# A change to a kernel

A Trainium2 kernel in raw Bass for eight cores. Each change is traced through the code before it is run; then its result is given, and at the end why.

## The inputs

From the reference program:

~~~python
kernel_name = 'mk_recurrent_d1_jaxref_2048_8c30a0'
def setup_inputs(seed: int = 0):
    np.random.seed(seed)
    _w = jnp.asarray
    def _L0_attn_setup():
        import jax, jax.numpy as jnp
        import numpy as np
        B, S, H, D = (2, 4096, 16, 128)
        HID = H * D
        C = 128
        EPS = 1e-06
        key = jax.random.key(seed)
        ks = jax.random.split(key, 9)
        sc = 0.02
        w = lambda k: jax.random.normal(k, (HID, HID), jnp.float32) * sc
        return {'x': jax.random.normal(ks[0], (B, S, HID), jnp.float32), 'Wq': w(ks[1]), 'bq': jnp.zeros((HID,), jnp.float32), 'Wk': w(ks[2]), 'bk': jnp.zeros((HID,), jnp.float32), 'Wv': w(ks[3]), 'bv': jnp.zeros((HID,), jnp.float32), 'Wo': w(ks[4]), 'bo': jnp.zeros((HID,), jnp.float32)}
    _L0_attn_in = _L0_attn_setup()
    def _L0_ffn_setup():
        import jax, jax.numpy as jnp
        import numpy as np
        EPS = 1e-05
        key = jax.random.key(seed)
        k1, k2 = jax.random.split(key)
        B, S, D_IN, D_OUT = (8, 2048, 2048, 2048)
        x = jax.random.normal(k1, (B, S, D_IN), dtype=jnp.float32)
        W = jax.random.normal(k2, (D_IN, D_OUT), dtype=jnp.float32)
        ln_w = jnp.ones((D_IN,), dtype=jnp.float32)
        ln_b = jnp.zeros((D_IN,), dtype=jnp.float32)
        return {'x': x, 'W': W, 'ln_w': ln_w, 'ln_b': ln_b}
    _L0_ffn_in = _L0_ffn_setup()
    _d = {
        "L0_attn_x": _L0_attn_in["x"],
        "L0_attn_Wq": _L0_attn_in["Wq"],
        "L0_attn_bq": _L0_attn_in["bq"],
        "L0_attn_Wk": _L0_attn_in["Wk"],
        "L0_attn_bk": _L0_attn_in["bk"],
        "L0_attn_Wv": _L0_attn_in["Wv"],
        "L0_attn_bv": _L0_attn_in["bv"],
        "L0_attn_Wo": _L0_attn_in["Wo"],
        "L0_attn_bo": _L0_attn_in["bo"],
        "L0_ffn_W": _L0_ffn_in["W"],
        "L0_ffn_ln_w": _L0_ffn_in["ln_w"],
        "L0_ffn_ln_b": _L0_ffn_in["ln_b"],
    }
    _x0 = _d["L0_attn_x"]
    _d["L0_attn_x"] = jax.random.normal(jax.random.fold_in(jax.random.key(seed), 1), (8, 4096, 2048), dtype=_x0.dtype)
    del _x0
    return _d
~~~

## The kernel

This version passes the check below. Parts that the changes do not touch are left out, as marked.

~~~python
import numpy as np
import ml_dtypes
from contextlib import ExitStack
import concourse.bass as bass
import concourse.mybir as mybir
from concourse.bass_utils import run_bass_kernel_spmd
F32 = mybir.dt.float32
BF16 = mybir.dt.bfloat16
AF = mybir.ActivationFunctionType
ALU = mybir.AluOpType
AX = mybir.AxisListType.X
S = 4096
D = 2048
H = 16
T = 1024
NP = S // T
NT = D // 128
MT = T // 128
EPS_LN = 1e-5
EPS_AT = 1e-6
N_CORES = 8
NG = 160
QK0 = 32
# ... lines 24 to 37 stand in the diff
        turn.append(("g", g))
# ... lines 39 to 46 stand in the diff
TURN = turn_of_banks()
PLACE = {what: k for k, what in enumerate(TURN)}
def unit(p, h, s):
    return (p * H + h) * 2 + s
def slot_units(t):
    hh, r = divmod(t, 4)
# ... lines 53 to 61 left out
def build_nc():
    nc = bass.Bass("TRN2", target_bir_lowering=False, dynamic_dma_scratch_size=8192)
    x_in = nc.dram_tensor("x", [S, D], F32, kind="ExternalInput")
# ... lines 65 to 74 left out
    lnb_in = nc.dram_tensor("lnb", [128, NT], F32, kind="ExternalInput")
    identb_in = nc.dram_tensor("identb", [128, 128], BF16, kind="ExternalInput")
    maskb_in = nc.dram_tensor("maskb", [128, 128], BF16, kind="ExternalInput")
    wscf = nc.dram_tensor("wscf", [4, 128, 8192], BF16, kind="Internal")
    with ExitStack() as ctx:
        e_ = ctx.enter_context
        def sb(name, shape, dt, cx=None):
            return (cx or ctx).enter_context(nc.sbuf_tensor(name, shape, dt))
        ring = [sb(f"ring{i}", [128, 8192], BF16) for i in range(3)]
        state = sb("state", [128, D], F32)
        c_b = sb("c_b", [128, D], F32)
        sg = [sb(f"sg{i}", [128, 512], BF16) for i in range(8)]
        brow = [sb(f"brow{i}", [128, 512], F32) for i in range(2)]
        xy = [sb(f"xy{i}", [128, 512], F32) for i in range(4)]
        identb = sb("identb_s", [128, 128], BF16)
        maskb = sb("maskb_s", [128, 128], BF16)
        ones_b = sb("ones_b", [128, 128], BF16)
        ones_f = sb("ones_f", [128, 128], F32)
        bq = sb("bq", [128, NT], F32)
# ... lines 94 to 101 stand in the diff
        lst = [sb(f"lst{i}", [128, 4], F32) for i in range(2)]
        r2 = sb("r2", [128, 2 * MT], F32)
        eps_ln = sb("eps_ln", [128, 1], F32)
# ... lines 105 to 111 left out
        with ExitStack() as cx:
            tf = [sb(f"tf{i}", [128, 512], F32, cx) for i in range(2)]
            to = [sb(f"to{i}", [128, 512], F32, cx) for i in range(2)]
            with ExitStack() as cy:
                qh = [sb(f"qh{i}", [128, T], BF16, cy) for i in range(2)]
                kh = [sb(f"kh{i}", [128, T], BF16, cy) for i in range(2)]
# ... lines 118 to 124 left out
            with ExitStack() as cy:
                xln = [sb(f"xln{i}", [128, D], F32, cy) for i in range(2)]
                xn = [sb(f"xn{i}", [128, D], BF16, cy) for i in range(2)]
                big = [sb(f"big{i}", [128, NT * T], BF16, cy) for i in range(2)]
                with ExitStack() as cz:
                    stg = [sb(f"stg{i}", [128, D], F32, cz) for i in range(2)]
                    tern = [sb(f"tern{i}", [128, D], BF16, cz) for i in range(4)]
# ... lines 132 to 148 stand in the diff
        s_br = [sem(f"br{i}") for i in range(2)]
        s_stg = [sem(f"stg{i}") for i in range(2)]
# ... lines 151 to 157 stand in the diff
        s_kv = sem("kv")
        s_z = sem("z")
        s_out = sem("out")
        s_aseq = sem("aseq")
        s_evq = sem("evq")
# ... lines 163 to 175 stand in the diff
        s_vev = sem("vev")
        s_fev = sem("fev")
        s_oev = sem("oev")
        s_yd = sem("yd")
# ... lines 180 to 186 left out
        s_nrm = sem("nrm")
        s_bn = sem("bn")
        s_xn = sem("xn")
# ... lines 190 to 196 stand in the diff
            return big[(2 * p + 1) % 3]
        def blocks(ap):
            return ap.rearrange("p (j c) -> p j c", c=128)
# ... lines 200 to 213 stand in the diff
                        "p (i t) -> p i t", t=T)[:, :, m * 128:(m + 1) * 128],
                    in_=xn[g % 2][:, :]).then_inc(s_xt[g % 2], 16)
            def load_bias(p, e):
                k = p * 8 + e
                if 2 <= e < 6:
                    sync.wait_ge(s_vev, p * 32 + (e - 1) * 8)
                elif e >= 6:
                    sync.wait_ge(s_oev, p * 32 + (e - 5) * 8)
                elif p > 0:
                    sync.wait_ge(s_oev, (p - 1) * 32 + (e + 3) * 8)
                src = (bv_in, bo_in)[e // 4]
                n = e % 4
                sync.dma_start(
                    out=brow[k % 2][:, :],
                    in_=src[0:1, n * 512:(n + 1) * 512].broadcast_to([128, 512])
                    ).then_inc(s_br[k % 2], 16)
            def load_piece(a, second):
                n, q = divmod(a, 4)
                k = a + 16 * second
                if second:
                    if a < 2:
# ... lines 235 to 242 stand in the diff
            def store_piece(b):
                n, q = divmod(b, 4)
                sync.wait_ge(s_wp, b + 1)
                sync.dma_start(out=wscf[n, :, q * D:(q + 1) * D],
                               in_=wpr[b % 2][:, 0:D]).then_inc(s_wst[b % 2], 16)
            def load_xr(p, n, m):
# ... lines 249 to 315 stand in the diff
                p, ci = divmod(c, NCHUNK)
                sl = c % 3
                if c >= 3:
                    gpsimd.wait_ge(s_mm, 8 * (c - 2))
                if ci < 4:
                    src = wv_in[ci, :, :]
                elif ci < 12:
                    src = wqk_in[ci - 4, :, :]
                elif ci % 2 == 0:
                    n = (ci - 12) // 2
                    src = wscf[n, :, :]
                    if p == 0:
                        gpsimd.wait_ge(s_wst[0], 16 * (2 * n + 2))
                        gpsimd.wait_ge(s_wst[1], 16 * (2 * n + 2))
                else:
                    src = wo_in[(ci - 12) // 2, :, :]
# ... lines 332 to 335 left out
            def store_y(k):
                pn, m = divmod(k, 8)
                p, n = divmod(pn, 4)
                g = p * MT + m
                gpsimd.wait_ge(s_yd, k + 1)
# ... lines 341 to 357 stand in the diff
        @block.scalar
        def _(scalar):
            chain = 0
            def chained(i):
                nonlocal chain
                chain += 1
                i.then_inc(s_aseq, 1)
                scalar.wait_ge(s_aseq, chain)
            def ln_rs(g):
                i = g % 2
                p, m = divmod(g, MT)
                r2c = (p % 2) * MT + m
                scalar.wait_ge(s_bn, g + 1)
                chained(scalar.activation(lst[i][:, 0:1], mv[i][:, 1:2], AF.Ln,
                                          bias=eps_ln[:, :]))
                scalar.activation(lst[i][:, 1:2], lst[i][:, 0:1], AF.Exp, scale=-0.5)
                chained(scalar.activation(lst[i][:, 2:3], lst[i][:, 0:1], AF.Exp,
                                          scale=-1.0))
                chained(scalar.activation(lst[i][:, 3:4], mv[i][:, 1:2], AF.Ln,
                                          bias=eps_ln[:, :], scale=lst[i][:, 2:3]))
                scalar.activation(r2[:, r2c:r2c + 1], lst[i][:, 3:4], AF.Exp,
                                  scale=-0.5).then_inc(s_r, 1)
            def evict_qk(p, t):
                h, r = divmod(t, 4)
                j = p * 64 + t
                b = (bq, bk)[r // 2]
                scalar.wait_ge(s_mm, p * NG + QK0 + t + 1)
                bank = pj[PLACE["g", p * NG + QK0 + t] % 4]
                if j >= 2:
                    scalar.wait_ge(s_kq, j - 1)
                if p > 0 and t < 2:
                    scalar.wait_ge(s_yd, p * 32)
                scalar.activation(ee[j % 2][:, :], bank[:, :], AF.Exp,
                                  bias=b[:, h:h + 1])
                scalar.activation(er[j % 2][:, :], bank[:, :], AF.Relu,
                                  bias=b[:, h:h + 1]).then_inc(s_evq, 1)
            def recip_z(u):
                scalar.wait_ge(s_z, u + 1)
                if u > 0:
                    scalar.wait_ge(s_nrm, u)
# ... lines 398 to 402 left out
            def state_first(u, h):
                if u % 2 == 1:
                    scalar.wait_ge(s_st, u)
                elif u >= 32:
# ... lines 407 to 409 left out
                scalar.copy(kvb[u % 2][:, 0:128], state[:, h * 128:(h + 1) * 128]
                            ).then_inc(s_s0, 1)
            def state_rest(u):
                scalar.wait_ge(s_ch, u + 1)
                scalar.copy(kvb[u % 2][:, 128:512], ch[:, :]).then_inc(s_s13, 1)
            def attention(p, t):
                z, a, kv = slot_units(t)
                if z:
                    recip_z(unit(p, *z))
                if a:
# ... lines 420 to 425 stand in the diff
                                  accum_out=wstat[:, a:a + 1]).then_inc(s_abs, 1)
            def weigh_piece(b):
                q = b % 4
                scalar.wait_ge(s_ter, b + 1)
                for i in range(4):
                    k = q * 4 + i
                    last = scalar.activation(
                        wpr[b % 2][:, i * 512:(i + 1) * 512],
# ... lines 434 to 485 stand in the diff
            def chained(i):
                nonlocal chain
                chain += 1
                i.then_inc(s_vseq, 1)
# ... lines 490 to 507 stand in the diff
                k = p * 8 + n
                vector.wait_ge(s_mm, p * NG + n * 8 + m + 1)
                if m == 0:
                    vector.wait_ge(s_br[k % 2], 16 * (k // 2 + 1))
                c0 = m * D + n * 512
                vector.tensor_tensor(vbuf(p)[:, c0:c0 + 512],
                                     pj[PLACE["g", p * NG + n * 8 + m] % 4][:, :],
                                     brow[k % 2][:, :], ALU.add).then_inc(s_vev, 1)
            def finish_qk(p, t):
                h, r = divmod(t, 4)
# ... lines 518 to 526 left out
                vector.scalar_tensor_tensor(
                    dst[:, s * 512:(s + 1) * 512], ee[j % 2][:, :], 1.0,
                    er[j % 2][:, :], ALU.min, ALU.add).then_inc(s_kq, 1)
# ... lines 530 to 535 left out
            def mask(u):
# ... lines 537 to 539 left out
                vector.tensor_tensor(
                    blocks(am[u % 2][:, :]), blocks(pa[:, :]),
                    maskb[:, :].unsqueeze(1).broadcast_to([128, 4, 128]),
                    ALU.mult).then_inc(s_am, 1)
            def sum_k(u, p, h, s):
# ... lines 545 to 548 left out
                vector.tensor_tensor_scan(cum[:, :], k, k, kc[:, h:h + 1],
                                          ALU.add, ALU.bypass).then_inc(s_scan, 1)
# ... lines 551 to 558 left out
            def states(u, h):
# ... lines 560 to 568 left out
                vector.tensor_tensor(ch[:, 256:384], ch[:, 128:256], kv[:, 256:384],
                                     ALU.add).then_inc(s_ch, 1)
# ... lines 571 to 574 left out
            def normalise(u, p, h, s):
                vector.wait_ge(s_out, u + 1)
                vector.wait_ge(s_rz, u + 1)
                vector.tensor_tensor(
                    bass.AP(vbuf(p), s * 4 * D + h * 128,
                            [[NT * T, 128], [D, 4], [1, 128]]),
                    blocks(po[:, :]), blocks(rz[:, :]), ALU.mult).then_inc(s_nrm, 1)
            def attention(p, t):
                z, a, kv = slot_units(t)
                if a:
                    u = unit(p, *a)
                    k_tokens(u)
                    mask(u)
                    sum_k(u, p, *a)
                if z:
                    normalise(unit(p, *z), p, *z)
                if kv:
                    u = unit(p, *kv)
                    states(u, kv[0])
                    q_sum_k(u, *kv)
# ... lines 595 to 597 left out
            def threshold_out():
                tot = pj[PLACE["scale", 0] % 4]
                vector.wait_ge(s_scl, 1)
                vector.tensor_scalar(thr[:, 0:1], tot[:, 0:1], 0.5 / (D * D), None,
                                     ALU.mult)
                vector.tensor_scalar(thr[:, 1:2], tot[:, 0:1], -0.5 / (D * D), None,
                                     ALU.mult).then_inc(s_thr, 1)
            def ternary(b):
                n, q = divmod(b, 4)
                k = 16 + b
# ... lines 608 to 614 stand in the diff
                vector.scalar_tensor_tensor(
                    tern[q][:, :], stg[k % 2][:, :], thr[:, 0:1], tern[q][:, :],
                    ALU.is_gt, ALU.subtract).then_inc(s_ter, 1)
            def evict_f(p, n, m):
                j = (p * 4 + n) * 8 + m
                i = FO0 + n * 16 + m
                vector.wait_ge(s_mm, p * NG + i + 1)
                if j >= 2:
                    vector.wait_ge(s_silu, j - 1)
                if p == 0 and m == 0:
                    vector.wait_ge(s_cb, n + 1)
                r2c = (p % 2) * MT + m
                vector.scalar_tensor_tensor(
                    tf[j % 2][:, :], pj[PLACE["g", p * NG + i] % 4][:, :], r2[:, r2c:r2c + 1],
                    c_b[:, n * 512:(n + 1) * 512], ALU.mult, ALU.add
                    ).then_inc(s_fev, 1)
            def evict_o(p, n, m):
# ... lines 632 to 634 left out
                vector.wait_ge(s_mm, p * NG + i + 1)
                if m == 0:
                    vector.wait_ge(s_br[k % 2], 16 * (k // 2 + 1))
                if j >= 2:
                    vector.wait_ge(s_yd, j - 1)
                vector.tensor_tensor(to[j % 2][:, :],
                                     pj[PLACE["g", p * NG + i] % 4][:, :],
                                     brow[k % 2][:, :], ALU.add).then_inc(s_oev, 1)
                vector.wait_ge(s_oev, j + 1)
                vector.wait_ge(s_silu, j + 1)
                chained(vector.tensor_tensor(to[j % 2][:, :], to[j % 2][:, :],
                                             sg[m][:, :], ALU.mult))
                vector.wait_ge(s_xr[j % 4], 16 * (j // 4 + 1))
                vector.tensor_tensor(xy[j % 4][:, :], to[j % 2][:, :], xy[j % 4][:, :],
                                     ALU.add).then_inc(s_yd, 1)
            vector.memset(eps_ln[:, :], EPS_LN)
            vector.memset(eps_at[:, :], EPS_AT)
            vector.memset(ones_b[:, :], 1.0)
# ... lines 653 to 684 stand in the diff
                        if t == SCALE_SLOT:
# ... lines 686 to 704 stand in the diff
                k = PLACE[what]
                if k >= 4:
# ... lines 707 to 714 stand in the diff
                        p, i = divmod(n, NG)
                        if i < QK0:
                            tensor.wait_ge(s_vev, p * 32 + i + 1)
                        elif i < FO0:
                            tensor.wait_ge(s_evq, p * 64 + i - QK0 + 1)
                        elif (i - FO0) % 16 < 8:
                            tensor.wait_ge(
                                s_fev, p * 32 + (i - FO0) // 16 * 8 + i % 8 + 1)
                        else:
                            tensor.wait_ge(
                                s_oev, p * 32 + (i - FO0) // 16 * 8 + i % 8 + 1)
                return pj[k % 4]
            def wait_chunk(c, j):
                tensor.wait_ge(s_w[c % 3][j], 16 * (c // 3 + 1))
            def rows(p, i, c, src, m):
                bank = take_bank(("g", p * NG + i))
                for k in range(NT):
                    if i % 8 == 0 and k % 4 == 0:
                        wait_chunk(c, k // 4)
                    last = tensor.matmul(
                        bank[:, :], src(k, m), ring[c % 3][:, k * 512:(k + 1) * 512],
                        start=(k == 0), stop=(k == NT - 1))
                last.then_inc(s_mm, 1)
            def columns(p, h, r, c):
                bank = take_bank(("g", p * NG + QK0 + h * 4 + r))
# ... lines 740 to 742 left out
                for k in range(NT):
                    if h % 2 == 0 and r % 2 == 0 and k % 8 == 0:
                        wait_chunk(c, r + k // 8)
                    last = tensor.matmul(
# ... lines 747 to 750 left out
                last.then_inc(s_mm, 1)
            def scores(u, p, h, s):
# ... lines 753 to 756 left out
                for j in range(4):
                    c0 = s * 512 + j * 128
                    last = tensor.transpose(pxt[u % 2][:, j * 128:(j + 1) * 128],
                                            k[:, c0:c0 + 128], identb[:, :])
                last.then_inc(s_kt, 1)
                if u > 0:
                    tensor.wait_ge(s_am, u)
                for j in range(4):
                    c0 = s * 512 + j * 128
                    last = tensor.matmul(pa[:, j * 128:(j + 1) * 128],
                                         k[:, c0:c0 + 128], q[:, c0:c0 + 128],
                                         start=True, stop=True)
                last.then_inc(s_a, 1)
            def outer(u, p, h, s):
                tensor.wait_ge(s_kft, u + 1)
                for j in range(4):
                    v0 = (s * 4 + j) * D + h * 128
                    last = tensor.matmul(px[u % 2][:, j * 128:(j + 1) * 128],
# ... lines 775 to 777 left out
                last.then_inc(s_kv, 1)
            def outputs(u, p, h, s):
# ... lines 780 to 787 left out
                if u > 0:
                    tensor.wait_ge(s_nrm, u)
                for j in range(4):
                    c0 = s * 512 + j * 128
                    v0 = (s * 4 + j) * D + h * 128
                    tensor.matmul(po[:, j * 128:(j + 1) * 128],
                                  kvb[u % 2][:, j * 128:(j + 1) * 128],
                                  q[:, c0:c0 + 128], start=True, stop=False)
                    last = tensor.matmul(po[:, j * 128:(j + 1) * 128],
# ... lines 797 to 799 left out
                last.then_inc(s_out, 1)
            def attention(p, t):
                z, a, kv = slot_units(t)
                if z:
                    outputs(unit(p, *z), p, *z)
                if a:
                    scores(unit(p, *a), p, *a)
                if kv:
                    outer(unit(p, *kv), p, *kv)
            def ternary(t):
                if t == SCALE_SLOT:
                    bank = take_bank(("scale", 0))
# ... lines 812 to 835 stand in the diff
                    return xbuf(p)[:, c0:c0 + 128]
# ... lines 837 to 866 stand in the diff
    if "nc" not in _NC_CACHE:
        _NC_CACHE["nc"] = build_nc()
    return _NC_CACHE["nc"]
def kernel(L0_attn_x, L0_attn_Wq, L0_attn_bq, L0_attn_Wk, L0_attn_bk,
# ... lines 871 to 874 left out
    def colmajor16(v):
        return np.ascontiguousarray(
            np.asarray(v, dtype=np.float32).reshape(NT, 128).T)
    def tiles(w, width):
        w = np.asarray(w, dtype=np.float32).reshape(NT, 128, D // width, width)
        return np.ascontiguousarray(w.transpose(2, 1, 0, 3)).reshape(
            D // width, 128, NT * width)
# ... lines 882 to 906 left out
~~~

## The check

Each version is built for the chip and then run in the instruction-level simulator with its race detector on. The run must end, and the outputs must be finite and agree with the reference within bounds. A version can fail by a data race, a semaphore race, a deadlock, NaN or inf, wrong values, a read of memory that it has not written, or a refusal by the build. The simulator fills memory that was never written with NaN and refuses most reads of bytes that still belong to an earlier tile.

## Change 1, to the kernel above

~~~diff
--- before.py
+++ after.py
@@ -24,14 +24,23 @@
 FO0 = 96
 NCHUNK = 20
 LAST_SLOT = 68
-SCALE_SLOT = 15
+SCALE_SLOT = 20
 def tern_slot(b):
-    return 17 + (11 * b) // 4
-def c_slot(n):
-    return tern_slot(4 * n + 3) + 2
+    return 22 + (19 * b) // 4
 TERN_AT = {tern_slot(b): b for b in range(16)}
-C_AT = {c_slot(n): n for n in range(4)}
-B_AT = {c_slot(n) + 1: n for n in range(4)}
+B_AT = {tern_slot(4 * n + 3) + 3: n for n in range(4)}
+def abs_step(a):
+    return 17 + 2 * a if a < 7 else QK0 + 2 * (a - 7) + 1
+ABS_AT = {abs_step(a): a for a in range(16)}
+def ln_step(p, m):
+    if p == 0:
+        return FO0 + 16 * (2 + m // 4) + 2 + 4 * (m % 4)
+    return FO0 + 16 * (m // 2) + 8 + 4 * (m % 2)
+LN_AT = [{ln_step(p, m): (p + 1) * MT + m for m in range(MT)} if p + 1 < NP else {}
+         for p in range(NP)]
+def of_fo(i):
+    n, m = divmod(i - FO0, 16)
+    return n, m % 8, m >= 8
 def turn_of_banks():
     turn = []
     for g in range(NP * NG):
@@ -39,8 +48,6 @@
         t = g - QK0
         if t == SCALE_SLOT:
             turn.append(("scale", 0))
-        if t in C_AT:
-            turn.append(("c", C_AT[t]))
         if t in B_AT:
             turn.append(("b", B_AT[t]))
     return turn
@@ -94,8 +101,6 @@
         bk = sb("bk", [128, NT], F32)
         lnw = sb("lnw_s", [128, NT], F32)
         lnb = sb("lnb_s", [128, NT], F32)
-        lnb3 = sb("lnb3", [128, 3 * NT], BF16)
-        lnr = sb("lnr", [128, 2 * NT], F32)
         kc = sb("kc", [128, H], F32)
         bst = [sb(f"bst{i}", [128, 24], F32) for i in range(2)]
         mv = [sb(f"mv{i}", [128, 2], F32) for i in range(2)]
@@ -132,17 +137,19 @@
                 with ExitStack() as cz:
                     wpr = [sb(f"wpr{i}", [128, 2 * D], BF16, cz) for i in range(2)]
                 big.append(sb("big2", [128, NT * T], BF16, cy))
-        c3 = xy[0]
+                xfirst = xln + stg
         pj = [e_(nc.psum_tensor(f"pj{i}", [128, 512], F32)) for i in range(4)]
         px = [e_(nc.psum_tensor(f"px{i}", [128, 512], F32)) for i in range(2)]
-        pxt = [t.ap().bitcast(BF16) for t in px]
         pa = e_(nc.psum_tensor("pa", [128, 512], F32))
         po = e_(nc.psum_tensor("po", [128, 512], F32))
+        pxt = [t.ap().bitcast(BF16) for t in px]
+        ptr = pxt + [t.ap().bitcast(BF16) for t in (pa, po)]
         def sem(name):
             return e_(nc.semaphore(name))
+        s_id = sem("id")
         s_ini = sem("ini")
         s_w = [[sem(f"w{i}_{j}") for j in range(4)] for i in range(3)]
-        s_x = [sem(f"x{i}") for i in range(2)]
+        s_x = [sem(f"x{i}") for i in range(4)]
         s_xt = [sem(f"xt{i}") for i in range(2)]
         s_xr = [sem(f"xr{i}") for i in range(4)]
         s_ys = [sem(f"ys{i}") for i in range(4)]
@@ -151,7 +158,7 @@
         s_wst = [sem(f"wst{i}") for i in range(2)]
         s_mm = sem("mm")
         s_scl = sem("scl")
-        s_cmm = sem("cmm")
+        s_tr = sem("tr")
         s_bmm = sem("bmm")
         s_kt = sem("kt")
         s_a = sem("a")
@@ -163,13 +170,15 @@
         s_silu = sem("silu")
         s_abs = sem("abs")
         s_wp = sem("wp")
-        s_c3 = sem("c3")
+        s_xc = sem("xc")
         s_cb = sem("cb")
         s_lnz = sem("lnz")
         s_rz = sem("rz")
         s_s0 = sem("s0")
         s_s13 = sem("s13")
         s_r = sem("r")
+        s_pseq = sem("pseq")
+        s_acc = sem("acc")
         s_vseq = sem("vseq")
         s_vini = sem("vini")
         s_kq = sem("kq")
@@ -190,7 +199,7 @@
         s_ter = sem("ter")
         s_wsum = sem("wsum")
         s_thr = sem("thr")
-        INI_ALL = 6 * 16
+        INI_ALL = 5 * 16
         def xbuf(p):
             return big[(2 * p) % 3]
         def vbuf(p):
@@ -200,14 +209,27 @@
         block = e_(nc.Block())
         @block.sync
         def _(sync):
+            def load_first(m):
+                if m >= 4:
+                    sync.wait_ge(s_xn, m - 3)
+                sync.dma_start(out=xfirst[m % 4][:, :],
+                               in_=x_in[m * 128:(m + 1) * 128, :]
+                               ).then_inc(s_x[m % 4], 16)
             def load_x(g):
-                if g >= 2:
-                    sync.wait_ge(s_xn, g - 1)
+                if g % MT == 0:
+                    sync.wait_ge(s_nrm, g // MT * 32)
+                sync.wait_ge(s_xn, g - 1)
                 sync.dma_start(out=xln[g % 2][:, :],
                                in_=x_in[g * 128:(g + 1) * 128, :]
                                ).then_inc(s_x[g % 2], 16)
             def transpose_x(g):
                 p, m = divmod(g, MT)
+                if g == MT:
+                    sync.wait_ge(s_wst[0], 8 * 16)
+                    sync.wait_ge(s_wst[1], 8 * 16)
+                    sync.wait_ge(s_acc, 16)
+                if m == 0 and p > 1:
+                    sync.wait_ge(s_mm, (p - 1) * NG)
                 sync.wait_ge(s_xn, g + 1)
                 sync.dma_start_transpose(
                     out=xbuf(p)[:, :].rearrange(
@@ -235,8 +257,11 @@
                         sync.wait_ge(s_abs, 15 + a)
                     else:
                         sync.wait_ge(s_wst[a % 2], 16 * (a // 2))
+                        sync.wait_ge(s_acc, a - 1)
                 elif a >= 2:
                     sync.wait_ge(s_abs, a - 1)
+                else:
+                    sync.wait_ge(s_xn, MT)
                 sync.dma_start(out=stg[k % 2][:, :],
                                in_=wf_in[n, :, q * D:(q + 1) * D]
                                ).then_inc(s_stg[k % 2], 16)
@@ -249,67 +274,55 @@
                 k = (p * 4 + n) * 8 + m
                 if k >= 4:
                     sync.wait_ge(s_ys[k % 4], 16 * (k // 4))
-                elif k == 0:
-                    sync.wait_ge(s_cb, 4)
                 g = p * MT + m
                 sync.dma_start(out=xy[k % 4][:, :],
                                in_=x_in[g * 128:(g + 1) * 128, n * 512:(n + 1) * 512]
                                ).then_inc(s_xr[k % 4], 16)
-            load_x(0)
-            load_x(1)
-            load_bias(0, 0)
-            load_bias(0, 1)
-            for m in range(MT):
-                transpose_x(m)
-                if m + 2 < MT:
-                    load_x(m + 2)
-            for p in range(NP):
-                if p == 0:
-                    for a in range(4):
-                        load_piece(a, 0)
-                load_bias(p, 2)
-                if p == 0:
-                    for a in range(4, 8):
-                        load_piece(a, 0)
-                load_bias(p, 3)
-                if p == 0:
-                    for a in range(8, 16):
-                        load_piece(a, 0)
-                load_bias(p, 4)
-                load_bias(p, 5)
-                if p == 0:
+            def ternary(i):
+                t = i - QK0
+                if i in ABS_AT and ABS_AT[i] >= 2:
+                    load_piece(ABS_AT[i], 0)
+                if i == 15:
+                    sync.wait_ge(s_mm, 14)
+                    load_piece(0, 0)
+                    load_piece(1, 0)
+                if t == SCALE_SLOT - 1:
                     load_piece(0, 1)
                     load_piece(1, 1)
-                    for b in range(16):
-                        store_piece(b)
-                        if b + 2 < 16:
-                            load_piece(b + 2, 1)
-                for n in range(4):
-                    for m in range(4):
+                if t - 1 in TERN_AT:
+                    store_piece(TERN_AT[t - 1])
+                if t - 4 in TERN_AT and TERN_AT[t - 4] + 2 < 16:
+                    load_piece(TERN_AT[t - 4] + 2, 1)
+            load_first(0)
+            load_first(1)
+            load_bias(0, 0)
+            load_first(2)
+            load_first(3)
+            load_bias(0, 1)
+            for m in range(4, MT):
+                load_first(m)
+            for p in range(NP):
+                for i in range(NG):
+                    if p == 0:
+                        ternary(i)
+                    if i in (8, 16, 24, 32):
+                        load_bias(p, i // 8 + 1)
+                    if i < FO0:
+                        continue
+                    n, m, o = of_fo(i)
+                    if not o and m < 4:
                         load_xr(p, n, m)
-                    g = (p + 1) * MT + 2 * n
-                    if p + 1 < NP:
-                        if n == 0:
-                            sync.wait_ge(s_nrm, (p + 1) * 32)
-                        if n == 0 and p == 0:
-                            sync.wait_ge(s_wst[0], 8 * 16)
-                            sync.wait_ge(s_wst[1], 8 * 16)
-                            sync.wait_ge(s_cmm, 4)
-                        load_x(g)
-                        load_x(g + 1)
-                    load_xr(p, n, 4)
-                    if p + 1 < NP:
-                        if n == 0 and p > 0:
-                            sync.wait_ge(s_mm, p * NG)
-                        transpose_x(g)
-                    for m in range(5, 8):
-                        load_xr(p, n, m)
-                    if p + 1 < NP:
-                        transpose_x(g + 1)
-                    if n < 2:
-                        load_bias(p, 6 + n)
-                    elif p + 1 < NP:
-                        load_bias(p + 1, n - 2)
+                    if o and 2 <= m < 6:
+                        load_xr(p, n, m + 2)
+                    if i + 5 in LN_AT[p]:
+                        load_x(LN_AT[p][i + 5])
+                    if i - 2 in LN_AT[p]:
+                        transpose_x(LN_AT[p][i - 2])
+                    if o and m == 7:
+                        if n < 2:
+                            load_bias(p, 6 + n)
+                        elif p + 1 < NP:
+                            load_bias(p + 1, n - 2)
         @block.gpsimd
         def _(gpsimd):
             def load_chunk(c):
@@ -341,17 +354,49 @@
                 gpsimd.dma_start(
                     out=y_out[g * 128:(g + 1) * 128, n * 512:(n + 1) * 512],
                     in_=xy[k % 4][:, :]).then_inc(s_ys[k % 4], 16)
-            for c in range(NP * NCHUNK + 2):
-                if c < NP * NCHUNK:
-                    load_chunk(c)
-                p, ci = divmod(c - 2, NCHUNK)
-                if c >= 3 and (ci - 1) % 2 == 1 and ci - 1 >= 13:
-                    store_y((p * 4 + (ci - 14) // 2) * 8 + 7)
-                if c >= 3 and ci == 0 and p > 0:
-                    store_y((p * 4 - 1) * 8 + 7)
-                if c >= 2 and ci >= 13 and ci % 2 == 1:
-                    for m in range(7):
-                        store_y((p * 4 + (ci - 13) // 2) * 8 + m)
+            chain = 0
+            def chained(i):
+                nonlocal chain
+                chain += 1
+                i.then_inc(s_pseq, 1)
+                gpsimd.wait_ge(s_pseq, chain)
+            def constants(b):
+                n, q = divmod(b, 4)
+                acc = c_b[:, n * 512:(n + 1) * 512]
+                gpsimd.wait_ge(s_ter, b + 1)
+                part = [stg[b % 2][:, 1024 + 512 * i:1536 + 512 * i] for i in range(2)]
+                for i in range(4):
+                    k = q * 4 + i
+                    piece = tern[q][:, i * 512:(i + 1) * 512]
+                    if k == 0:
+                        chained(gpsimd.tensor_scalar(acc, piece, lnb[:, 0:1], None,
+                                                     ALU.mult))
+                        continue
+                    chained(gpsimd.tensor_scalar(part[i % 2], piece, lnb[:, k:k + 1],
+                                                 None, ALU.mult))
+                    last = gpsimd.tensor_tensor(acc, acc, part[i % 2], ALU.add)
+                    if i < 3:
+                        chained(last)
+                last.then_inc(s_acc, 1)
+                gpsimd.wait_ge(s_acc, b + 1)
+            load_chunk(0)
+            gpsimd.wait_ge(s_xn, 3)
+            load_chunk(1)
+            gpsimd.wait_ge(s_mm, 6)
+            load_chunk(2)
+            gpsimd.wait_ge(s_ini, INI_ALL)
+            for p in range(NP):
+                for i in range(NG):
+                    if p == 0 and i - 1 - QK0 in TERN_AT:
+                        constants(TERN_AT[i - 1 - QK0])
+                    c = p * NCHUNK + (i + 1) // 8 + 2
+                    if i % 8 == 7 and c < NP * NCHUNK:
+                        load_chunk(c)
+                    k = p * NG + i - 1
+                    if k > FO0 and (k % NG == NG - 1 or i - 1 >= FO0):
+                        n, m, o = of_fo(k % NG)
+                        if o:
+                            store_y((k // NG * 4 + n) * 8 + m)
             store_y(NP * 32 - 1)
             for i in range(4):
                 gpsimd.wait_ge(s_ys[i], 16 * (NP * 32 // 4))
@@ -420,6 +465,13 @@
                     state_first(unit(p, *a), a[0])
                 if kv:
                     state_rest(unit(p, *kv))
+            def silu(p, n, m):
+                j = (p * 4 + n) * 8 + m
+                scalar.wait_ge(s_fev, j + 1)
+                if j >= 8:
+                    scalar.wait_ge(s_yd, j - 7)
+                scalar.activation(sg[m][:, :], tf[j % 2][:, :], AF.Silu
+                                  ).then_inc(s_silu, 1)
             def abs_piece(a):
                 scalar.wait_ge(s_stg[a % 2], 16 * (a // 2 + 1))
                 scalar.activation(stg[a % 2][:, :], stg[a % 2][:, :], AF.Abs,
@@ -434,52 +486,54 @@
                         tern[q][:, i * 512:(i + 1) * 512], AF.Copy,
                         scale=lnw[:, k:k + 1])
                 last.then_inc(s_wp, 1)
-            def ternary(t):
+            def ternary(i):
+                t = i - QK0
+                if i in ABS_AT:
+                    abs_piece(ABS_AT[i])
                 if t - 1 in TERN_AT:
                     weigh_piece(TERN_AT[t - 1])
-                if t in C_AT:
-                    n = C_AT[t]
-                    scalar.wait_ge(s_cmm, n + 1)
-                    if n > 0:
-                        scalar.wait_ge(s_bmm, n)
-                    scalar.copy(c3[0:3, :], pj[PLACE["c", n] % 4][0:3, :]
-                                ).then_inc(s_c3, 1)
                 if t in B_AT:
                     n = B_AT[t]
                     scalar.wait_ge(s_bmm, n + 1)
                     scalar.copy(c_b[:, n * 512:(n + 1) * 512],
                                 pj[PLACE["b", n] % 4][:, :]).then_inc(s_cb, 1)
-            scalar.dma_start(out=identb[:, :], in_=identb_in[:, :]).then_inc(s_ini, 16)
+            def copy_x(m):
+                for half in range(2):
+                    scalar.wait_ge(s_tr, 2 * m + half + 1)
+                    last = scalar.copy(
+                        xbuf(0)[:, :].rearrange("p (i t) -> p i t", t=T)[
+                            :, half * 8:half * 8 + 8, m * 128:(m + 1) * 128],
+                        blocks(ptr[(2 * m + half) % 4][:, :]))
+                last.then_inc(s_xc, 1)
+            scalar.dma_start(out=identb[:, :], in_=identb_in[:, :]).then_inc(s_id, 16)
             scalar.dma_start(out=maskb[:, :], in_=maskb_in[:, :]).then_inc(s_ini, 16)
             scalar.dma_start(out=bq[:, :], in_=bq_in[:, :]).then_inc(s_ini, 16)
             scalar.dma_start(out=bk[:, :], in_=bk_in[:, :]).then_inc(s_ini, 16)
             scalar.dma_start(out=lnw[:, :], in_=lnw_in[:, :]).then_inc(s_ini, 16)
             scalar.dma_start(out=lnb[:, :], in_=lnb_in[:, :]).then_inc(s_ini, 16)
             scalar.wait_ge(s_vini, 1)
+            ln_rs(0)
+            ln_rs(1)
             for m in range(MT):
-                ln_rs(m)
+                copy_x(m)
+                if m + 2 < MT:
+                    ln_rs(m + 2)
             scalar.wait_ge(s_ini, INI_ALL)
-            for a in range(16):
-                abs_piece(a)
             for p in range(NP):
-                for t in range(64):
-                    evict_qk(p, t)
-                    attention(p, t)
+                for i in range(NG):
+                    t = i - QK0
+                    if QK0 <= i < FO0:
+                        evict_qk(p, t)
+                    if 0 <= t <= LAST_SLOT:
+                        attention(p, t)
+                    if i >= FO0:
+                        n, m, o = of_fo(i)
+                        if not o:
+                            silu(p, n, m)
                     if p == 0:
-                        ternary(t)
-                for n in range(4):
-                    for m in range(MT):
-                        j = (p * 4 + n) * 8 + m
-                        if n == 0 and 64 + m <= LAST_SLOT:
-                            attention(p, 64 + m)
-                        scalar.wait_ge(s_fev, j + 1)
-                        if j >= 8:
-                            scalar.wait_ge(s_yd, j - 7)
-                        scalar.activation(sg[m][:, :], tf[j % 2][:, :], AF.Silu
-                                          ).then_inc(s_silu, 1)
-                    if p + 1 < NP:
-                        ln_rs((p + 1) * MT + 2 * n)
-                        ln_rs((p + 1) * MT + 2 * n + 1)
+                        ternary(i)
+                    if i in LN_AT[p]:
+                        ln_rs(LN_AT[p][i])
         @block.vector
         def _(vector):
             chain = 0
@@ -490,18 +544,26 @@
                 vector.wait_ge(s_vseq, chain)
             def ln_stats(g):
                 i = g % 2
-                vector.wait_ge(s_x[i], 16 * (g // 2 + 1))
+                if g < MT:
+                    xs = xfirst[g % 4]
+                    vector.wait_ge(s_x[g % 4], 16 * (g // 4 + 1))
+                else:
+                    xs = xln[i]
+                    vector.wait_ge(s_x[i], 16 * (2 + (g - MT) // 2 + 1))
                 for j in range(4):
                     last = vector.bn_stats(bst[i][:, j * 6:(j + 1) * 6],
-                                           xln[i][:, j * 512:(j + 1) * 512])
+                                           xs[:, j * 512:(j + 1) * 512])
                 chained(last)
                 vector.bn_aggr(mv[i][:, :], bst[i][:, :]).then_inc(s_bn, 1)
             def ln_apply(g):
                 i = g % 2
+                xs = xfirst[g % 4] if g < MT else xln[i]
                 vector.wait_ge(s_r, g + 1)
-                if g >= 2:
-                    vector.wait_ge(s_xt[i], 16 * (g // 2))
-                vector.tensor_scalar(xn[i][:, :], xln[i][:, :], mv[i][:, 0:1],
+                if 2 <= g < MT + 2:
+                    vector.wait_ge(s_tr, 2 * (g - 1))
+                elif g >= MT + 2:
+                    vector.wait_ge(s_xt[i], 16 * ((g - MT) // 2))
+                vector.tensor_scalar(xn[i][:, :], xs[:, :], mv[i][:, 0:1],
                                      lst[i][:, 1:2], ALU.subtract, ALU.mult
                                      ).then_inc(s_xn, 1)
             def evict_v(p, n, m):
@@ -608,7 +670,7 @@
                 vector.wait_ge(s_stg[k % 2], 16 * (k // 2 + 1))
                 vector.wait_ge(s_thr, 1)
                 if n > 0:
-                    vector.wait_ge(s_cmm, n)
+                    vector.wait_ge(s_acc, b - 3)
                     vector.wait_ge(s_wp, b - 3)
                 chained(vector.tensor_scalar(tern[q][:, :], stg[k % 2][:, :],
                                              thr[:, 1:2], None, ALU.is_lt))
@@ -653,32 +715,29 @@
             vector.memset(ones_f[:, :], 1.0)
             vector.memset(kc[:, :], 0.0)
             vector.memset(state[:, :], 0.0).then_inc(s_vini, 1)
-            vector.wait_ge(s_vini, 1)
             ln_stats(0)
+            ln_stats(1)
             ln_apply(0)
             vector.wait_ge(s_ini, INI_ALL)
-            split = lnb3[:, :].rearrange("p (i c) -> p i c", c=3)
-            rest = [lnr[:, 0:NT], lnr[:, NT:2 * NT]]
-            chained(vector.tensor_copy(split[:, :, 0], lnb[:, :]))
-            chained(vector.tensor_tensor(rest[0], lnb[:, :], split[:, :, 0],
-                                         ALU.subtract))
-            chained(vector.tensor_copy(split[:, :, 1], rest[0]))
-            chained(vector.tensor_tensor(rest[1], rest[0], split[:, :, 1],
-                                         ALU.subtract))
-            vector.tensor_copy(split[:, :, 2], rest[1]).then_inc(s_vini, 1)
-            ln_stats(1)
-            ln_apply(1)
             for p in range(NP):
-                for n in range(4):
-                    for m in range(MT):
-                        if p == 0 and n == 0 and m + 2 < MT:
-                            ln_stats(m + 2)
-                        evict_v(p, n, m)
-                        if p == 0 and n == 0 and m + 2 < MT:
-                            ln_apply(m + 2)
-                for t in range(64):
-                    attention(p, t)
-                    finish_qk(p, t)
+                for i in range(NG):
+                    t = i - QK0
+                    if p == 0 and i + 2 < MT:
+                        ln_stats(i + 2)
+                    if p == 0 and i + 1 < MT:
+                        ln_apply(i + 1)
+                    if i < QK0:
+                        evict_v(p, i // 8, i % 8)
+                    if 0 <= t <= LAST_SLOT:
+                        attention(p, t)
+                    if QK0 <= i < FO0:
+                        finish_qk(p, t)
+                    if i >= FO0:
+                        n, m, o = of_fo(i)
+                        if o:
+                            evict_o(p, n, m)
+                        else:
+                            evict_f(p, n, m)
                     if p == 0:
                         if t == SCALE_SLOT - 1:
                             threshold()
@@ -686,19 +745,10 @@
                             threshold_out()
                         if t in TERN_AT:
                             ternary(TERN_AT[t])
-                for n in range(4):
-                    for m in range(MT):
-                        if n == 0 and 64 + m <= LAST_SLOT:
-                            attention(p, 64 + m)
-                        evict_f(p, n, m)
-                    g = (p + 1) * MT + 2 * n
-                    for m in range(MT):
-                        evict_o(p, n, m)
-                        if p + 1 < NP:
-                            if m == 0 or m == 4:
-                                ln_stats(g + m // 4)
-                            if m == 1 or m == 5:
-                                ln_apply(g + m // 4)
+                    if i in LN_AT[p]:
+                        ln_stats(LN_AT[p][i])
+                    if i - 1 in LN_AT[p]:
+                        ln_apply(LN_AT[p][i - 1])
         @block.tensor
         def _(tensor):
             def take_bank(what):
@@ -707,8 +757,6 @@
                     kind, n = TURN[k - 4]
                     if kind == "scale":
                         tensor.wait_ge(s_thr, 1)
-                    elif kind == "c":
-                        tensor.wait_ge(s_c3, n + 1)
                     elif kind == "b":
                         tensor.wait_ge(s_cb, n + 1)
                     else:
@@ -812,24 +860,28 @@
                     tensor.wait_ge(s_wsum, 1)
                     tensor.matmul(bank[:, 0:1], ones_f[:, :], wsum[:, :],
                                   start=True, stop=True).then_inc(s_scl, 1)
-                if t in C_AT:
-                    n = C_AT[t]
-                    bank = take_bank(("c", n))
-                    tensor.wait_ge(s_ter, 4 * n + 4)
-                    for k in range(NT):
-                        c0 = (k % 4) * 512
-                        last = tensor.matmul(bank[0:3, :], lnb3[:, k * 3:(k + 1) * 3],
-                                             tern[k // 4][:, c0:c0 + 512],
-                                             start=(k == 0), stop=(k == NT - 1))
-                    last.then_inc(s_cmm, 1)
                 if t in B_AT:
                     n = B_AT[t]
                     bank = take_bank(("b", n))
-                    tensor.wait_ge(s_c3, n + 1)
-                    tensor.matmul(bank[:, :], ones_f[0:3, :], c3[0:3, :],
+                    tensor.wait_ge(s_acc, 4 * n + 4)
+                    tensor.matmul(bank[:, :], ones_f[:, :],
+                                  c_b[:, n * 512:(n + 1) * 512],
                                   start=True, stop=True).then_inc(s_bmm, 1)
-            tensor.wait_ge(s_ini, INI_ALL)
-            tensor.wait_ge(s_vini, 2)
+            def transpose_x(m):
+                tensor.wait_ge(s_xn, m + 1)
+                if m >= 2:
+                    tensor.wait_ge(s_xc, m - 1)
+                for half in range(2):
+                    bank = ptr[(2 * m + half) % 4]
+                    for k in range(8):
+                        c0 = (half * 8 + k) * 128
+                        last = tensor.transpose(bank[:, k * 128:(k + 1) * 128],
+                                                xn[m % 2][:, c0:c0 + 128],
+                                                identb[:, :])
+                    last.then_inc(s_tr, 1)
+            tensor.wait_ge(s_vini, 1)
+            tensor.wait_ge(s_id, 16)
+            transpose_x(0)
             for p in range(NP):
                 def xtile(k, m):
                     c0 = k * T + m * 128
@@ -837,30 +889,33 @@
                 def otile(k, m):
                     c0 = m * D + k * 128
                     return vbuf(p)[:, c0:c0 + 128]
-                c0 = p * NCHUNK
-                for n in range(4):
-                    for m in range(MT):
-                        if n == 0:
-                            g = p * MT + m
+                for i in range(NG):
+                    t = i - QK0
+                    c = p * NCHUNK + i // 8
+                    if i < MT:
+                        if p == 0:
+                            if i + 1 < MT:
+                                transpose_x(i + 1)
+                            tensor.wait_ge(s_xc, i + 1)
+                        else:
+                            g = (p - 1) * MT + i
                             tensor.wait_ge(s_xt[g % 2], 16 * (g // 2 + 1))
-                        rows(p, n * 8 + m, c0 + n, xtile, m)
-                for t in range(64):
-                    h, r = divmod(t, 4)
-                    columns(p, h, r, c0 + 4 + h // 2)
-                    if t == 4:
+                    if i == QK0 + 4:
                         tensor.wait_ge(s_vev, (p + 1) * 32)
-                    attention(p, t)
+                    if i == FO0 + 8:
+                        tensor.wait_ge(s_nrm, (p + 1) * 32)
+                    if i < QK0:
+                        rows(p, i, c, xtile, i % 8)
+                    elif i < FO0:
+                        columns(p, t // 4, t % 4, c)
+                    elif of_fo(i)[2]:
+                        rows(p, i, c, otile, i % 8)
+                    else:
+                        rows(p, i, c, xtile, i % 8)
+                    if 0 <= t <= LAST_SLOT:
+                        attention(p, t)
                     if p == 0:
                         ternary(t)
-                for n in range(4):
-                    for m in range(MT):
-                        rows(p, FO0 + n * 16 + m, c0 + 12 + 2 * n, xtile, m)
-                        if n == 0 and 64 + m <= LAST_SLOT:
-                            attention(p, 64 + m)
-                    if n == 0:
-                        tensor.wait_ge(s_nrm, (p + 1) * 32)
-                    for m in range(MT):
-                        rows(p, FO0 + n * 16 + 8 + m, c0 + 13 + 2 * n, otile, m)
     return nc
 _NC_CACHE = {}
 def _get_nc():
~~~

### Trace

1. Hunks in order.
- Slots: `SCALE_SLOT` 20, `tern_slot` `22 + (19 * b) // 4`; `C_AT` goes; `ABS_AT`, `ln_step`, `LN_AT`, `of_fo` arrive.
- Buffers: `lnb3`, `lnr`, `c3` go; `xfirst = xln + stg`; `ptr` is a bf16 view of px, pa, po.
- Semaphores: `s_id`, `s_tr`, `s_xc`, `s_pseq`, `s_acc` arrive, `s_cmm` and `s_c3` go, `s_x` grows to four, `INI_ALL` is 80.
- Sync: `load_first`, rewritten `load_x`/`transpose_x`, one loop over i.
- GpSimd: `constants(b)` accumulates into `c_b`, with temporaries in `stg`; chunk and y schedule rewritten.
- Scalar: `silu`, `copy_x`, per-step loop. Vector: `ln_stats`/`ln_apply` sources, per-step loop. Tensor: `transpose_x`, ones matmul on `c_b`, per-step loop.

2. First x tiles. Does a later load overwrite a tile still being read? `load_first(4)` writes `xfirst[0]` after `sync.wait_ge(s_xn, m - 3)`, which is s_xn >= 1, raised by `ln_apply(0)`, the last reader. For m=7 it is s_xn >= 4, raised by tile 3. Pieces 0 and 1 enter stg after `sync.wait_ge(s_xn, MT)`. The counts for `s_x[0]` are 16 (tile 0), 32 (tile 4), then 48 for g=8 from `16 * (2 + (g - MT) // 2 + 1)`. They agree.

3. PE transposes. `transpose_x(m)` writes banks (2m)%4 and (2m+1)%4 after `s_xc >= m - 1`, so m=2 reuses the banks of m=0 after the copy of tile 0. Each half writes 8*128 bf16 columns, 2 KiB, one bank. Both source and output are bf16, with unit step and even runs, which the Trainium skill's PSUM page describes as landing each element at its own address. `ln_apply(2)` overwrites `xn[0]` after `s_tr >= 2`, tile 0's two halves. Rows i waits `s_xc >= i + 1`. Scores later write pa and po after all eight of those waits. No hole is found here.

4. Constants and aliasing. `stg` and `wpr` are opened in successive `cz` stacks, so `wpr[b%2][:, 0:D]` (4 KiB) lies over the lower half of an 8 KiB `stg`. The GpSimd temporaries use columns 1024 to 2047, the upper half, after `s_ter >= b + 1`, when the Vector engine has read the piece. The next load of that slot waits `s_wst` and `s_acc >= a - 1`, so piece 2 waits for constants(0). `tern[q]` is rewritten after `s_acc >= b - 3` and `s_wp >= b - 3`. Dependent GpSimd instructions are chained; a reuse of `part[i % 2]` two instructions later also lies behind a chained wait. All operands are in SBUF, legal for GpSimd. The ones matmul then sums `acc` across partitions after `s_acc >= 4n + 4`, and the scalar copy overwrites `c_b` only after `s_bmm`.

5. Slot timing in pass 0. `tern_slot(15)` is 22 + 71 = 93, so i=125; its weighing and store are at i=126, constants(15) at i=126, B for n=3 at t=96, i=128. `evict_f` with n=3 first runs at i=144 and needs s_cb >= 4. Chunk 18 is loaded at i=127 after its pieces are stored. For n=1, B is at t=58 and its use at i=112. These close without a cycle.

6. Layer norm of the next pass, run by hand. For p=0, `ln_step` is `FO0 + 16 * (2 + m // 4) + 2 + 4 * (m % 4)`:
- m=0: 96+32+2 = 130; m=3: 142
- m=4: 96+48+2 = 146; m=7: 96+48+2+12 = 158

For p=1 the other formula gives 104, 108, 120, ..., 156.

7. Does each consumer's offset stay inside `for i in range(NG)`, i from 0 to 159?
- Load: `i + 5 in LN_AT[p]`, i = 125 to 153: inside.
- Statistics and `ln_rs` at i = 130 to 158: inside.
- `ln_apply`: `i - 1 in LN_AT[p]`, i = 131 to 159: inside, just.
- Transpose: `if i - 2 in LN_AT[p]:`, i = 132, 136, ..., 156, then 158 + 2 = 160: outside.

At p=0 the DMA transpose of g = 15 would belong to i=160, which the loop never reaches. At p=1 the test uses `LN_AT[1]`, whose keys start at 104, and its tiles are 16 to 23. Is there another call of Sync's `transpose_x`? The printed Sync program has only this one, and nothing follows the inner loop to flush it. Passes 1 and 2 end at 156 + 2 = 158, so only pass 0 loses a tile.

8. Who waits on that transpose? In pass 0 the odd tiles sent are 9, 11 and 13, each adding 16 to `s_xt[1]`, so it stands at 48. In pass 1 the tensor queue does, for i=7, `g = (p - 1) * MT + i` = 7 and `tensor.wait_ge(s_xt[g % 2], 16 * (g // 2 + 1))`, which is 64. For i=5 it asks 48, which is met. So the PE stops before row 7 of pass 1.

9. Can a later transpose raise `s_xt[1]` to 64 and turn the hang into stale data? The next odd one is g=17, at Sync step i=110 of pass 1. Sync must first pass i=8, where `load_bias(1, 2)` waits `s_vev >= 1*32 + (2-1)*8 = 40`. The Vector engine raises s_vev once per v row; row 7 of pass 1 is the fortieth and needs `s_mm >= 160 + 8`, which the stopped PE never gives. So s_vev stays at 39, Sync stays at i=8, and the PE stays on 64. GpSimd at i=7 of pass 1 loads chunk c = 20+1+2 = 23, which waits s_mm >= 8*21 = 168, also never met. The cycle is complete and independent of timing.

10. Does pass 0 fail in some other way before that? Bank order: `take_bank` follows TURN, with "b" appended after its "g" step, as the PE issues rows then `ternary`. `transpose_x(8)` into `big[2]`, which lies over stg and tern, waits all stores and `s_acc >= 16`. `load_x(8)` waits `s_nrm >= 32`, the end of the pass's attention. The first `cy` buffers beyond qh and kh are among lines left out, so their aliasing cannot be checked further. Nothing printed shows an earlier race.

11. Weighing: the missing transpose of tile 15 is certain on every schedule, and it stops the PE, Sync, Vector and GpSimd early in pass 1. Nothing found in pass 0 precedes it. The forecast is a hang, with the PE waiting for `s_xt[1]` to reach 64 while it stands at 48.

Verdict before the run: it deadlocks (chance of passing: 3 in 100).

### Result

The version deadlocked.

~~~text
DeadlockException: Deadlock detected!
simulate(): machine quiescent with 5 timeline(s) still parked — deadlock:
  Core 0: PE waits for SP, SP waits for DVE, DVE waits for PE.
  Core 0: PE is stuck at I-15311 (EventSemaphore, just before kernel.py:782): xt1 (Sem119) is 48 and must be >= 64. SP I-314 (DmaTransposeAnt, kernel.py:234) would add 16, but comes 33 instructions after I-281, where SP is stuck; 7 more instructions would add to it.
  Core 0: SP is stuck at I-281 (EventSemaphore, just before kernel.py:248): vev (Sem160) is 39 and must be >= 40. DVE I-6450 (TensorTensor, kernel.py:575) would add 1, but comes 1 instruction after I-6449, where DVE is stuck; 88 more instructions would add to it.
  Core 0: DVE is stuck at I-6449 (EventSemaphore, just before kernel.py:575): mm (Sem134) is 167 and must be >= 168. PE I-15328 (Matmult, kernel.py:782) would add 1, but comes 17 instructions after I-15311, where PE is stuck; 472 more instructions would add to it.
  Core 0: ACT is stuck at I-2468 (EventSemaphore, just before kernel.py:435): mm (Sem134) is 167 and must be >= 193. PE I-15328 (Matmult, kernel.py:782) would add 1, but comes 17 instructions after I-15311, where PE is stuck; 472 more instructions would add to it.
  Core 0: PL is stuck at I-1038 (EventSemaphore, just before kernel.py:346): mm (Sem134) is 167 and must be >= 168. PE I-15328 (Matmult, kernel.py:782) would add 1, but comes 17 instructions after I-15311, where PE is stuck; 472 more instructions would add to it.
~~~

## Trying a fix

Steps 7 to 9 of the trace already found this fault: `xt1` is 48 of 64 because tile 15's transpose belongs to i=160. SP at `vev` 39 and DVE at `mm` 167 close the cycle. A repair must issue that transpose once, for instance after pass 0's loop.

~~~diff
--- before.py
+++ after.py
@@ -324,4 +324,6 @@
                         elif p + 1 < NP:
                             load_bias(p + 1, n - 2)
+                if NG - 2 in LN_AT[p]:
+                    transpose_x(LN_AT[p][NG - 2])
         @block.gpsimd
         def _(gpsimd):
~~~

Only `LN_AT[0]` has key 158, so exactly tile 15 is added and `s_xt[1]` reaches 64. The transpose waits for `s_xn >= 16`, raised at Vector step 159, which needs nothing that Sync issues afterwards. Later counts, such as `ln_apply(17)` waiting for 64, also agree. The remaining risk is a race in pass 1 or later that the hang hid, above all among buffers whose declarations are left out; the printed waits order the visible ones. Chance of passing: 80 in 100.

The patched version passed the check.

The passing run confirms that the dropped transpose was the fault and that the hang hid no second failure that this check finds; the patched version was not run on a chip. The patch cures the fault: it issues the missing DMA and gives up no part of the change. Testing `i - 1` instead of `i - 2` for Sync's transpose would be another place to mend, which no run tested.

## Why change 1 failed

The rule follows from the code: every wait needs an increment that some engine can issue without first getting past that wait. An action placed a fixed offset after a keyed step also needs that later step to exist in the loop, or something that issues the remainder. Before the change, Sync called `transpose_x(g)` and `transpose_x(g + 1)` outright for each n, so no offset could drop a tile. A chip would hang too, because the code gives no other increment that can run (not run on a chip).

The trace in hindsight. Steps 7 to 9 decided it, and the message shows the semaphore values that they derived. It also shows the Scalar engine parked, which step 11 leaves out of its list.

Step 3 is false in "Scores later write pa and po": `scores` writes `pxt` and `pa`, and `po` is written by `outputs`. Step 4 is false in "two instructions later": `part[i % 2]` is written again two turns of the loop later, which is four instructions after its previous write, and the chained waits still cover it. Neither slip touches the cause.

Step 10 left the aliasing among left-out lines open. The patched version ran to its end under the race detector without a report, so the check found no fault there.

To carry over. When phases are folded into one step loop and an action runs a fixed number of steps after a keyed step, check that the largest key plus that offset stays below the loop's bound in every pass, or that something issues the remainder.
